# A change to a kernel

A Trainium2 kernel in raw Bass. Each change is traced through the code before it is run; then its result is given, and at the end why.

## The reference

~~~python
import numpy as np
import jax
import jax.numpy as jnp
def _softmax(x, axis=-1):
    return jax.nn.softmax(x, axis=axis)
def _gelu(x):
    return jax.nn.gelu(x, approximate=True)
def _silu(x):
    return jax.nn.silu(x)
def _sigmoid(x):
    return jax.nn.sigmoid(x)
def _layernorm(x, axis=-1, eps=1e-05):
    m = jnp.mean(x, axis=axis, keepdims=True)
    v = jnp.var(x, axis=axis, keepdims=True)
    return (x - m) / jnp.sqrt(v + eps)
def _scatter_add(tgt, idx, src, axis=0):
    return tgt.at[idx].add(src)
def _segment_sum(src, seg, n):
    return jax.ops.segment_sum(src, seg, n)
kernel_name = 'mk_gnn_preln_d2_gnn_r8_2a121a'
def setup_inputs(seed: int=0):
    np.random.seed(seed)
    _w = jnp.asarray
    def _rec_inputs():
        import jax
        import jax.numpy as jnp
        _gk = jax.random.key(seed)
        x = -6.415e-05 + 1 * jax.random.normal(jax.random.fold_in(_gk, 1), (1250, 512), jnp.float32)
        src = jax.random.randint(jax.random.fold_in(_gk, 2), (40000,), 0, 1250, jnp.int32)
        dst = jax.random.randint(jax.random.fold_in(_gk, 3), (40000,), 0, 1250, jnp.int32)
        _o = jnp.argsort(dst, stable=True)
        src = src[_o]
        dst = dst[_o]
        edge_attr_64 = 0.000279952 + 1.00013 * jax.random.normal(jax.random.fold_in(_gk, 12), (40000, 64), jnp.float32)
        edge_weight = jax.random.uniform(jax.random.fold_in(_gk, 14), (40000,), jnp.float32, 0.0, 0.999999)
        return (x, src, dst, edge_attr_64, edge_weight)
    x, src, dst, edge_attr_64, edge_weight = _rec_inputs()
    def _L0_gnn_setup():
        import jax, jax.numpy as jnp
        import numpy as np
        N_NODES = 2500
        N_EDGES = 40000
        HIDDEN = 512
        EDGE_DIM = 64
        LN_EPS = 1e-05
        def mish(x):
            return x * jnp.tanh(jax.nn.softplus(x))
        key = jax.random.key(seed)
        ks = jax.random.split(key, 8)
        s = lambda fan_in: 1.0 / np.sqrt(fan_in)
        return {'x': jax.random.normal(ks[0], (N_NODES, HIDDEN), dtype=jnp.float32), 'edge_index': jax.random.randint(ks[1], (2, N_EDGES), 0, N_NODES, dtype=jnp.int64), 'edge_attr': jax.random.normal(ks[2], (N_EDGES, EDGE_DIM), dtype=jnp.float32), 'W1': jax.random.normal(ks[3], (2 * HIDDEN + EDGE_DIM, HIDDEN), dtype=jnp.float32) * s(2 * HIDDEN + EDGE_DIM), 'b1': jnp.zeros((HIDDEN,), dtype=jnp.float32), 'W2': jax.random.normal(ks[4], (HIDDEN, HIDDEN), dtype=jnp.float32) * s(HIDDEN), 'b2': jnp.zeros((HIDDEN,), dtype=jnp.float32), 'W3': jax.random.normal(ks[5], (2 * HIDDEN, HIDDEN), dtype=jnp.float32) * s(2 * HIDDEN), 'b3': jnp.zeros((HIDDEN,), dtype=jnp.float32), 'W4': jax.random.normal(ks[6], (HIDDEN, HIDDEN), dtype=jnp.float32) * s(HIDDEN), 'b4': jnp.zeros((HIDDEN,), dtype=jnp.float32), 'gamma': jnp.ones((HIDDEN,), dtype=jnp.float32), 'beta': jnp.zeros((HIDDEN,), dtype=jnp.float32)}
    _L0_gnn_all = _L0_gnn_setup()
    _L0_gnn_in = {k: v for k, v in _L0_gnn_all.items() if k in ('W1', 'b1', 'W2', 'b2', 'W3', 'b3', 'W4', 'b4', 'gamma', 'beta')}
    del _L0_gnn_all
    def _L1_gnn_setup():
        import jax, jax.numpy as jnp
        import numpy as np
        N_NODES = 12500
        N_EDGES = 400000
        IN_F = 512
        OUT_F = 512
        RANK = 64
        key = jax.random.key(seed)
        ks = jax.random.split(key, 8)
        inp = jax.random.normal(ks[0], (N_NODES, IN_F), dtype=jnp.float32)
        U = jax.random.normal(ks[1], (IN_F, RANK), dtype=jnp.float32) / np.sqrt(IN_F)
        s = jax.random.uniform(ks[2], (RANK,), dtype=jnp.float32)
        Vt = jax.random.normal(ks[3], (RANK, OUT_F), dtype=jnp.float32) / np.sqrt(RANK)
        bias = jax.random.normal(ks[4], (OUT_F,), dtype=jnp.float32) * 0.01
        edge_row = jax.random.randint(ks[5], (N_EDGES,), 0, N_NODES, dtype=jnp.int64 if jax.config.jax_enable_x64 else jnp.int32)
        edge_col = jax.random.randint(ks[6], (N_EDGES,), 0, N_NODES, dtype=jnp.int64 if jax.config.jax_enable_x64 else jnp.int32)
        edge_val = jax.random.uniform(ks[7], (N_EDGES,), dtype=jnp.float32)
        return {'input': inp, 'U': U, 's': s, 'Vt': Vt, 'bias': bias, 'edge_row': edge_row, 'edge_col': edge_col, 'edge_val': edge_val}
    _L1_gnn_all = _L1_gnn_setup()
    _L1_gnn_in = {k: v for k, v in _L1_gnn_all.items() if k in ('U', 's', 'Vt', 'bias')}
    del _L1_gnn_all
    return {'x': x, 'src': src, 'dst': dst, 'edge_attr_64': edge_attr_64, 'edge_weight': edge_weight, 'L0_gnn_W1': _L0_gnn_in['W1'], 'L0_gnn_b1': _L0_gnn_in['b1'], 'L0_gnn_W2': _L0_gnn_in['W2'], 'L0_gnn_b2': _L0_gnn_in['b2'], 'L0_gnn_W3': _L0_gnn_in['W3'], 'L0_gnn_b3': _L0_gnn_in['b3'], 'L0_gnn_W4': _L0_gnn_in['W4'], 'L0_gnn_b4': _L0_gnn_in['b4'], 'L0_gnn_gamma': _L0_gnn_in['gamma'], 'L0_gnn_beta': _L0_gnn_in['beta'], 'L1_gnn_U': _L1_gnn_in['U'], 'L1_gnn_s': _L1_gnn_in['s'], 'L1_gnn_Vt': _L1_gnn_in['Vt'], 'L1_gnn_bias': _L1_gnn_in['bias']}
def reference(x, src, dst, edge_attr_64, edge_weight, L0_gnn_W1, L0_gnn_b1, L0_gnn_W2, L0_gnn_b2, L0_gnn_W3, L0_gnn_b3, L0_gnn_W4, L0_gnn_b4, L0_gnn_gamma, L0_gnn_beta, L1_gnn_U, L1_gnn_s, L1_gnn_Vt, L1_gnn_bias):
    import jax
    import jax.numpy as jnp
    def _L0_gnn_ref(x, edge_index, edge_attr, W1, b1, W2, b2, W3, b3, W4, b4, gamma, beta):
        import jax, jax.numpy as jnp
        import numpy as np
        N_NODES = 2500
        N_EDGES = 40000
        HIDDEN = 512
        EDGE_DIM = 64
        LN_EPS = 1e-05
        def mish(x):
            return x * jnp.tanh(jax.nn.softplus(x))
        src, dst = (edge_index[0], edge_index[1])
        edge_feat = jnp.concatenate([x[src], x[dst], edge_attr], axis=-1)
        h = mish(edge_feat @ W1 + b1)
        messages = mish(h @ W2 + b2)
        agg = jax.ops.segment_sum(messages, dst, num_segments=x.shape[0])
        u = mish(jnp.concatenate([x, agg], axis=-1) @ W3 + b3)
        out = u @ W4 + b4
        y = x + out
        mu = jnp.mean(y, axis=-1, keepdims=True)
        var = jnp.mean(jnp.square(y - mu), axis=-1, keepdims=True)
        return (y - mu) * jax.lax.rsqrt(var + LN_EPS) * gamma + beta
    def _L1_gnn_ref(input, U, s, Vt, bias, edge_row, edge_col, edge_val):
        import jax, jax.numpy as jnp
        import numpy as np
        N_NODES = 12500
        N_EDGES = 400000
        IN_F = 512
        OUT_F = 512
        RANK = 64
        support = input @ U * s
        support = support @ Vt
        gathered = support[edge_col] * edge_val[:, None]
        output = jax.ops.segment_sum(gathered, edge_row, num_segments=input.shape[0])
        output = output + bias
        return jax.nn.relu(output)
    edge_index = jnp.stack([src, dst])
    h = jnp.maximum(_layernorm(x, axis=-1), 0.0)
    x = x + _L0_gnn_ref(h, edge_index, edge_attr_64, L0_gnn_W1, L0_gnn_b1, L0_gnn_W2, L0_gnn_b2, L0_gnn_W3, L0_gnn_b3, L0_gnn_W4, L0_gnn_b4, L0_gnn_gamma, L0_gnn_beta)
    h = jnp.maximum(_layernorm(x, axis=-1), 0.0)
    x = x + _L1_gnn_ref(h, L1_gnn_U, L1_gnn_s, L1_gnn_Vt, L1_gnn_bias, src, dst, edge_weight)
    return x
_drawn_inputs = setup_inputs
def setup_inputs(seed=0):
    import zlib
    import numpy as np
    out = dict(_drawn_inputs(seed))
    spreads = {'L0_gnn_b1': (0.0, 0.1),
     'L0_gnn_b2': (0.0, 0.1),
     'L0_gnn_b3': (0.0, 0.73),
     'L0_gnn_b4': (0.0, 0.51),
     'L0_gnn_gamma': (1.0, 0.2),
     'L0_gnn_beta': (0.0, 0.1)}
    factors = {'L1_gnn_bias': 35.785}
    for name, (base, spread) in spreads.items():
        noise = np.random.default_rng([zlib.crc32(name.encode()), seed]).standard_normal(out[name].shape)
        drawn = base * np.exp(spread * noise) if base else spread * noise
        out[name] = jnp.asarray(drawn.astype(out[name].dtype))
    for name, factor in factors.items():
        out[name] = (out[name] * factor).astype(out[name].dtype)
    return out
~~~

## The kernel

This version passes the check below. Parts that the changes do not touch are left out, as marked.

~~~python
import concourse.bass as bass
from concourse import mybir
from concourse.alu_op_type import AluOpType as ALU
from contextlib import ExitStack
F32 = mybir.dt.float32
F32R = mybir.dt.float32r
I32 = mybir.dt.int32
ACT = mybir.ActivationFunctionType
AX = mybir.AxisListType
P = 128
H = 512
KC = H // P
N = 1250
NCH = -(-N // P)
NP = NCH * P
NTAIL = N - (NCH - 1) * P
E = 40000
SUB = 4
G = SUB * P
NG = -(-E // G)
FULL = E // G
ETAIL = E - FULL * G
ED = 64
R = 64
WIN = 32
LN_EPS = 1e-5
XMAX = 20.0
SQ = 2.0 ** 32
LNSQ = 32 * 0.6931471805599453
HALF = [(0, 64), (64, 128)]
ZERO_DMAS = 5
M_EARLY = 6
BATCH = [(0, 5), (5, NCH)]
NBLK = [(0, 512), (512, 512), (1024, 256)]
NPAIR = N // 2 + 1
Q = 4
QC = NP // Q
HALFN = NP // 2
EQ = 8
EC = NP // EQ
EWIN = 16
KEYS = EQ * EWIN
HSUB = SUB // 2
SBLK = [(0, HALFN // 2), (HALFN // 2, NPAIR - HALFN // 2)]
BLK = [range(0, 4), range(4, 8), range(8, NCH)]
NB = len(BLK)
MSPLIT = [2, 4, 4]
EARLY = [64, 75]
class At:
    def __init__(self, reg, const):
        self.reg, self.const = reg, const
    def __add__(self, n):
        return At(self.reg, self.const + n)
    def val(self, mult=1, add=0):
        c = self.const * mult + add
        return c if self.reg is None else self.reg * (2 * SUB * mult) + c
    def group(self, mult=1, add=0):
        c = self.const // SUB * mult + add
        return c if self.reg is None else self.reg * (2 * mult) + c
    def pair(self, mult, add=0):
        c = self.const // (2 * SUB) * mult + add
        return c if self.reg is None else self.reg * mult + c
    @property
    def j(self):
        return self.const % SUB
    @property
    def par(self):
        return self.const // SUB % 2
    def has(self, n):
        return self.reg is not None or 0 <= self.const < n
def slots(eng, first, head, tail, last, step):
    for s in range(first, head):
        step(At(None, s))
    with eng.Fori(head // (2 * SUB), tail // (2 * SUB)) as i:
        for k in range(2 * SUB):
            step(At(i, k))
    for s in range(tail, last):
        step(At(None, s))
class Work:
    def __init__(self):
        self.of = {}
    def on(self, engine):
        def keep(program):
            self.of[engine] = program
        return keep
# ... lines 86 to 97 stand in the diff
        @blk.sync
        def _(e):
            run("sync", e)
        @blk.gpsimd
        def _(e):
            run("gpsimd", e)
        @blk.scalar
        def _(e):
            run("scalar", e)
        @blk.vector
        def _(e):
            run("vector", e)
        @blk.tensor
        def _(e):
            run("tensor", e)
class Chain:
    def __init__(self, s, s_gather, s_go):
        self.s, self.s_gather, self.s_go = s, s_gather, s_go
        self.n = self.g = 0
    def run(self, engine, e, steps, t=0):
        total_n = sum(by for who, by, _ in steps if who != "gather")
        total_g = sum(by for who, by, _ in steps if who == "gather")
        n, g, after_gather = self.n, self.g, False
        for who, by, step in steps:
            gather = who == "gather"
            if who == engine or (gather and engine == "gpsimd"):
                if after_gather:
                    e.wait_ge(self.s_gather, t * total_g + g)
                elif not (isinstance(t, int) and t * total_n + n == 0):
                    e.wait_ge(self.s, t * total_n + n)
                if gather:
                    e.sem_inc(self.s_go, 1)
                step(e, self.s_gather if gather else self.s)
            if gather:
                g += by
            else:
                n += by
            after_gather = gather
    def done(self, steps, times=1):
        self.n += times * sum(by for who, by, _ in steps if who != "gather")
        self.g += times * sum(by for who, by, _ in steps if who == "gather")
class Line:
    def __init__(self, sem):
        self.sem, self.n = sem, 0
    def inc(self, ins, by=1):
        ins.then_inc(self.sem, by)
        self.n += by
        return self.n
def gnn_two_layers(nc, x, src_idx, dst_rows, src_cols, dst_cols, eaT, ew_cols, W1, b1, W2, b2, W3, b3, W4, b4,
                   gamma, beta, U, sv, Vt, bias, out):
    ctx = ExitStack()
    names = set()
    def sem(name):
        assert name not in names
        names.add(name)
        return ctx.enter_context(nc.semaphore(name))
    def scope():
        st = ExitStack()
        return (st, lambda n, s, d=F32: st.enter_context(nc.sbuf_tensor(n, s, d)),
                lambda n, s=(P, 512): st.enter_context(nc.psum_tensor(n, list(s), F32)))
    def twice(sb, name, shape):
        st, sb_raw, _ = scope()
        with st:
            raw = sb_raw(name + "_raw", shape)
        return raw, sb(name, shape, F32R)
    def dram(name, shape, dt=F32):
        return nc.dram_tensor(name, shape, dt, kind="Internal").ap()
    def row_bcast(ap, n, parts):
        return ap.rearrange("(a n) -> a n", a=1).to_broadcast([parts, n])
    A_d = dram("A_tab", (NP, H))
    Bh_d = dram("Bh_tab", (NP, H))
    Bl_d = dram("Bl_tab", (NP, H))
    agg_d = dram("agg_tab", (NP, H))
    Sh_d = dram("Sh_tab", (NP, R))
    Sl_d = dram("Sl_tab", (NP, R))
    win_d = dram("win_tab", (NG, 4))
    M_d = dram("M_tab", (NP * EQ, EC))
    with ctx:
        pst, sb, _ = scope()
        ctx.enter_context(pst)
        ident = sb("ident", [P, P])
        iota_w = sb("iota_w", [P, WIN])
# ... lines 180 to 192 left out
        ev = [sb(f"ev{i}", [2 * WIN, H]) for i in range(2)]
# ... lines 194 to 273 left out
        def zero_m(e, i, landed):
            e.dma_start(M_d[i * P * EQ:(i + 1) * P * EQ, :].rearrange("(p r b) n -> p r (b n)", p=P, b=2),
                        zero[:, 0:2 * EC].rearrange("p (r n) -> p r n", r=1).to_broadcast([P, EQ // 2, 2 * EC]))\
             .then_inc(landed, 16)
# ... lines 278 to 283 left out
        with st:
# ... lines 285 to 297 left out
            span = sb1("span", [NG, 3])
            far = sb1("far", [1, 4])
            iota_i = sb1("iota_i", [P, WIN], I32)
# ... lines 301 to 337 left out
            with nc.Block() as blk:
# ... lines 339 to 364 left out
                def _(e):
# ... lines 366 to 394 left out
                    def windows():
# ... lines 396 to 399 left out
                        c_v.inc(e.tensor_reduce(span[:, 2:3], mx[:], AX.X, ALU.max))
                        link(e.tensor_scalar(win[:, 2:4], win[:, 2:4], float(NP - EWIN), None, ALU.min))
                        c_v.inc(e.scalar_tensor_tensor(span[:, 0:2], mx[:], float(WIN - EWIN), win[:, 2:4], ALU.add, ALU.subtract))
                        link(e.tensor_reduce(win[:, 0:1], win[:, 2:4], AX.X, ALU.min))
                        link(e.tensor_scalar(win[:, 0:1], win[:, 0:1], float(NP - WIN), None, ALU.min))
                        link(e.tensor_tensor(span[:, 2:3], span[:, 2:3], win[:, 0:1], ALU.subtract))
                        link(e.tensor_reduce(win[:, 1:2], span[:], AX.X, ALU.max))
                        v["win"] = c_v.n
                        c_v.inc(e.tensor_copy(dcol[:], dcoli[:]))
                    def iotas():
# ... lines 410 to 414 left out
                        link(e.tensor_scalar(iop_i[:], iop_i[:], WIN - 1, None, ALU.bitwise_and))
# ... lines 416 to 473 left out
                def _(e):
                    c_g.inc(e.memset(ident[:], 0.0))
                    c_g.inc(e.iota(iota_i[:], pattern=[[1, WIN]], base=0, channel_multiplier=0))
# ... lines 477 to 486 left out
                    for i in range(2):
                        e.wait_ge(c_tr, ZERO_DMAS + i + 3)
                        zero_m(e, i, q_z)
# ... lines 490 to 496 left out
                    for i in range(2, M_EARLY):
                        e.wait_ge(c_B, 2 * i)
                        zero_m(e, i, q_z)
# ... lines 500 to 613 left out
def edge_narrow(work, scope, sem, k):
# ... lines 615 to 620 left out
    load_v3, zero_m = k["load_v3"], k["zero_m"]
# ... lines 622 to 646 left out
    with st:
# ... lines 648 to 655 left out
        oh = [sb(f"oh{i}", [P, SUB, WIN]) for i in range(2)]
# ... lines 657 to 696 left out
        def _(e):
            def loads(u):
# ... lines 699 to 708 left out
                b = e.value_load(base_i[0:1, bass.ds(u.group(3), 1)], min_val=0, max_val=NP - WIN)
                wait(e, s_pre, u.val(1, -4))
                e.dma_start(eaW1[p][0:32, :].bitcast(F32), Bh_d[bass.ds(b, WIN), :]).then_inc(q_win[p], 16)
                e.dma_start(eaW1[p][32:64, :].bitcast(F32), Bl_d[bass.ds(b, WIN), :]).then_inc(q_win[p], 16)
# ... lines 713 to 727 left out
        def _(e):
# ... lines 729 to 746 left out
            def base(u):
                return e.value_load(base_i[0:1, bass.ds(u.group(3), 1)], min_val=0, max_val=NP - WIN)
            def accumulate(u, a, b):
# ... lines 750 to 754 left out
                e.dma_start(agg_d[bass.ds(b, WIN), :], ev[u.par][a * WIN:(a + 1) * WIN, :], accum_op=ALU.add)\
# ... lines 756 to 765 left out
            def step(s):
# ... lines 767 to 777 left out
                if q.j == 1 and q.has(4 * FULL):
                    if q.reg is None and q.const == 1:
                        e.wait_ge(q_z, 16 * (ZERO_DMAS + M_EARLY))
                    held[0] = base(q)
                    accumulate(q, 0, held[0])
                if s.j in ADJ_LAG:
                    lag, half = ADJ_LAG[s.j]
                    if (s + -lag).has(4 * FULL):
                        if half == 0 and s.reg is None and s.const == lag:
                            e.wait_ge(q_z, 16 * (ZERO_DMAS + M_EARLY))
                            e.wait_ge(q_zlate, 16 * (NCH - M_EARLY))
# ... lines 789 to 800 left out
        def _(e):
# ... lines 802 to 836 left out
            def seg(u):
# ... lines 838 to 843 left out
                for j in range(n):
                    m = e.matmul(bs[j * WIN:(j + 1) * WIN, :], oh[p][0:r, j, :], tm[(first.const + j) % MBUF][0:r, :],
# ... lines 846 to 864 left out
        def _(e):
# ... lines 866 to 898 left out
            def evac(u):
                e.wait_ge(s_seg, u.group(1, 1))
                wait(e, q_acc, u.group(16 * ACCS, -16 * ACCS))
                e.activation(ev[u.par][:], bs[0:ACCS * WIN, :], ACT.Copy).then_inc(a_ev, 1)
# ... lines 903 to 919 left out
            for i in range(M_EARLY, NCH):
                zero_m(e, i, q_zlate)
            slots(e, FIRST, LOOP0, LOOP1, LAST, step)
        @work.on("vector")
        def _(e):
# ... lines 925 to 937 left out
            def onehot(u):
                n = 1 if tail(u) else SUB
                wait(e, s_seg, u.group(1, -1))
                e.tensor_tensor(oh[u.par][:, 0:n, :],
                                iota_w[:].rearrange("p (s w) -> p s w", s=1).to_broadcast([P, n, WIN]),
                                drel[:, bass.ds(u.val(), n)].rearrange("p (s w) -> p s w", w=1).to_broadcast([P, n, WIN]),
# ... lines 944 to 975 left out
                e.scalar_tensor_tensor(khl[i][0:r, :, :],
                                       iota_k[0:r, :].rearrange("p (a k) -> p a k", a=1).to_broadcast([r, 2, KEYS]),
                                       kcol[0:r, c],
                                       wcol_hl[0:r, c, :].rearrange("p a (h k) -> p (a h) k", k=1).bitcast(F32)
                                       .to_broadcast([r, 2, KEYS]), ALU.is_equal, ALU.mult).then_inc(v_adj, 1)
            def evac(u):
                n = ACCS * WIN
                if tail(u):
                    e.wait_ge(s_seg, u.group(1, 1))
                    wait(e, q_acc, u.group(16 * ACCS, -16 * ACCS))
                    e.tensor_copy(ev[u.par][0:WIN, :], bs[0:WIN, :]).then_inc(s_ev, 1)
                    return
                e.wait_ge(a_ev, u.group(1, 1))
                e.tensor_tensor(ev[u.par][:], bs[n:2 * n, :], ev[u.par][:], ALU.add).then_inc(s_ev, 1)
            def step(s):
                u, m, v, f = s + DVE_PRE, s + -DVE_MSG, s + PRE_AHEAD, s + -(DVE_MSG + 1)
                if v.reg is None and v.const <= SUB:
                    if v.const in (0, 2):
                        square(v)
                        square(v + 1)
                    if v.const in (1, 3):
                        for w in (v + -1, v):
                            pre(w, 0)
                            pre(w, 1)
                    if v.const == SUB:
                        square(v)
                else:
                    if u.has(PRES):
                        pre(u, 0)
                    if v.has(PRES):
                        square(v)
                    if u.has(PRES):
                        pre(u, 1)
                for k in range(3):
                    g = s + PREP_AHEAD[k]
                    if g.j == 0 and g.has(4 * NG):
                        prep(g, k)
                if s.reg is None and s.const == -PREP_AHEAD[2]:
                    for j in range(SUB):
                        e.tensor_copy(bm[j][:, :], b2b[:]).then_inc(v_bias, 1)
                if (s + ADJ_AHEAD).has(MSGS):
                    adjacency(s + ADJ_AHEAD)
                if f.has(MSGS - SUB):
                    bias(f)
                if m.has(MSGS):
                    msg(m)
                h = s + -ONE_LAG
                if h.j == 0 and h.has(MSGS):
                    onehot(h)
                q = s + -(EV_LAG + 2)
                if q.j == 0 and q.has(MSGS):
                    evac(q)
                if s.reg is None and s.const == MSGS - 3:
                    split_w3x(e)
            slots(e, FIRST, LOOP0, LOOP1, LAST, step)
def edge_general(work, scope, sem, k):
    A_d, Bh_d, Bl_d, agg_d, eaT, src_cols, dst_cols, W1, W2, b2, dcol, ident, row_bcast = (
        k[n] for n in ("A_d", "Bh_d", "Bl_d", "agg_d", "eaT", "src_cols", "dst_cols", "W1", "W2", "b2", "dcol",
                       "ident", "row_bcast"))
    q_z, load_w3, load_ag, split_w3x, xpart, s_fin, s_agg = (
        k[n] for n in ("q_z", "load_w3", "load_ag", "split_w3x", "xpart", "s_fin", "s_agg"))
    load_v3, zero_m = k["load_v3"], k["zero_m"]
    st, sb, ps = scope()
    with st:
        idx_all = sb("g_idx_all", [P, 2, NG * SUB], I32)
        idx = sb("g_idx", [P, 2], I32)
        xa = sb("g_xa", [P, H])
        xb = sb("g_xb", [P, 2, H])
        ea = sb("g_ea", [ED, P])
        we = sb("g_we", [ED, H])
        w2 = sb("g_w2", [P, KC, H])
        b2b = sb("g_b2b", [P, H])
        rho = sb("g_rho", [P, H])
        t = sb("g_t", [P, H])
        tT = sb("g_tT", [P, KC, P])
        iota_i = sb("g_iota_i", [P, NP], I32)
        iota_n = sb("g_iota_n", [P, NP])
        oh = sb("g_oh", [P, NP])
        agg = sb("g_agg", [P, NCH, H])
        px, pT = ps("g_px"), ps("g_pT")
# ... lines 1056 to 1061 stand in the diff
            return lambda e, s: op(e)(*args, **kw).then_inc(s, 1)
        def mish():
            act = lambda e: e.activation
            return [("scalar", 1, one(act, rho[:], xa[:], ACT.Exp)),
                    ("scalar", 1, one(act, rho[:], rho[:], ACT.Square, bias=SQ, scale=SQ)),
                    ("scalar", 1, one(act, rho[:], rho[:], ACT.Ln, bias=0.5, scale=0.5 / (SQ * SQ))),
                    ("scalar", 1, one(act, rho[:], rho[:], ACT.Exp, scale=-1.0)),
                    ("vector", 1, one(lambda e: e.scalar_tensor_tensor, t[:], rho[:], 1.0, xa[:], ALU.subtract, ALU.mult))]
        def setup(e, s):
            e.wait_ge(q_k, 5 * 16)
            e.tensor_copy(iota_n[:], iota_i[:]).then_inc(s, 1)
            e.tensor_scalar(w2[:], w2[:], -1.0, None, ALU.mult).then_inc(s, 1)
            e.memset(agg[:], 0.0).then_inc(s, 1)
            e.memset(xa[:], 0.0).then_inc(s, 1)
        start = [("gpsimd", 1, one(lambda e: e.iota, iota_i[:], pattern=[[1, NP]], base=0, channel_multiplier=0)),
                 ("vector", 4, setup)]
        def subtile(i, r):
            def copy_idx(e, s):
                e.tensor_copy(idx[:], idx_all[:, :, bass.ds(i, 1)].rearrange("p a b -> p (a b)")).then_inc(s, 1)
            def gather(e, s):
                for dst, tab, col in ((xa[0:r, :], A_d, 0), (xb[0:r, 0, :], Bh_d, 1), (xb[0:r, 1, :], Bl_d, 1)):
                    e.indirect_dma_start(out=dst, out_offset=None, in_=tab, in_offset=bass.IndirectOffsetOnAxis(
                        ap=idx[0:r, col:col + 1], axis=0)).then_inc(s, 16)
            def load_ea(e, s):
                e.dma_start(ea[:, 0:r], eaT[:, bass.ds(i * P, r)]).then_inc(s, 16)
            def transposes(e, s):
                for c in range(KC):
                    last = e.transpose(pT[:, c * P:(c + 1) * P], t[:, c * P:(c + 1) * P], ident[:])
                last.then_inc(s, 1)
            def messages(e, s):
                for c in range(KC):
                    last = e.matmul(px[:, :], tT[:, c, :], w2[:, c, :], start=c == 0, stop=c == KC - 1)
                last.then_inc(s, 1)
            def products(half):
                def step(e, s):
                    for n in range(NCH // 2):
                        c = half * (NCH // 2) + n
                        last = e.matmul(pa[n][:, :], oh[0:r, c * P:(c + 1) * P], t[0:r, :], start=True, stop=True)
                    last.then_inc(s, 1)
                return step
            def adds(half):
                def step(e, s):
                    for n in range(NCH // 2):
                        c = half * (NCH // 2) + n
                        e.tensor_tensor(agg[:, c, :], agg[:, c, :], pa[n][:, :], ALU.add).then_inc(s, 1)
                return step
            tt = lambda e: e.tensor_tensor
            return [("vector", 1, copy_idx),
                    ("gather", 48, gather),
                    ("sync", 16, load_ea),
                    ("tensor", 1, one(lambda e: e.matmul, px[0:r, :], ea[:, 0:r], we[:], start=True, stop=True)),
                    ("vector", 1, one(tt, xa[0:r, :], xa[0:r, :], xb[0:r, 0, :], ALU.add)),
                    ("vector", 1, one(tt, xa[0:r, :], xa[0:r, :], xb[0:r, 1, :], ALU.add)),
                    ("vector", 1, one(tt, xa[0:r, :], xa[0:r, :], px[0:r, :], ALU.add)),
                    *mish(),
                    ("tensor", 1, transposes),
                    ("scalar", 1, one(lambda e: e.activation, tT[:].rearrange("p k n -> p (k n)"), pT[:, :], ACT.Copy)),
                    ("tensor", 1, messages),
                    ("vector", 1, one(tt, xa[:], px[:, :], b2b[:], ALU.add)),
                    *mish(),
                    ("vector", 1, one(lambda e: e.tensor_scalar, oh[:], iota_n[:], dcol[:, bass.ds(i, 1)], None, ALU.is_equal)),
                    ("tensor", 1, products(0)), ("vector", NCH // 2, adds(0)),
                    ("tensor", 1, products(1)), ("vector", NCH // 2, adds(1))]
        def program(engine, e):
            chain.n = chain.g = 0
            chain.run(engine, e, start)
            chain.done(start)
            with e.Fori(0, SUB * FULL) as i:
                chain.run(engine, e, subtile(i, P), i)
            chain.done(subtile(0, P), SUB * FULL)
            chain.run(engine, e, subtile(SUB * FULL, ETAIL))
            chain.done(subtile(0, P))
        @work.on("sync")
        def _(e):
            e.dma_start(idx_all[:, 0, :], src_cols).then_inc(q_k, 16)
            e.dma_start(idx_all[:, 1, :], dst_cols).then_inc(q_k, 16)
            e.dma_start(we[:], W1[2 * H:2 * H + ED, :]).then_inc(q_k, 16)
            e.dma_start(w2[:], W2.rearrange("(c p) n -> p c n", p=P)).then_inc(q_k, 16)
            e.dma_start(b2b[:], row_bcast(b2, H, P)).then_inc(q_k, 16)
            load_w3(e)
            load_v3(e)
            program("sync", e)
            e.wait_ge(chain.s, chain.n)
# ... lines 1145 to 1150 stand in the diff
        def _(e):
            program("gpsimd", e)
            e.wait_ge(s_out, 1)
# ... lines 1154 to 1159 stand in the diff
            program("vector", e)
            split_w3x(e)
        @work.on("tensor")
        def _(e):
            program("tensor", e)
            e.wait_ge(s_out, 1)
            e.sem_inc(s_fin, 1)
            for f in (0, 1):
                xpart(e, 0, f)
def node_stage(work, scope, sem, k):
    ident, iota_p, nTh, nTl, x1, S, sel, ag, q_ag = (
        k[n] for n in ("ident", "iota_p", "nTh", "nTl", "x1", "S", "sel", "ag", "q_ag"))
    x, b3, b4, W3, W4, rstd0, nmr0, M_d, Mb, VV, bhl, sums = (
        k[n] for n in ("x", "b3", "b4", "W3", "W4", "rstd", "nmr", "M_d", "Mb", "VV", "bhl", "sums"))
    gamma, beta, U, sv, Vt, bias, row_bcast, newton = (
        k[n] for n in ("gamma", "beta", "U", "sv", "Vt", "bias", "row_bcast", "newton"))
    pu, pt, po, xpart, load_ag, s_fin, s_agg, s_t, s_sum, q_v, s_bhl = (
        k[n] for n in ("pu", "pt", "po", "xpart", "load_ag", "s_fin", "s_agg", "s_t", "s_sum", "q_v", "s_bhl"))
    V3raw, V3l, q_v3 = (k[n] for n in ("V3raw", "V3l", "q_v3"))
    NORMS = [(0, 0), (1, 0), (0, 1), (1, 1), (0, 2), (1, 2), (0, 3), (1, 3), (0, 4), (1, 4)]
    st, sb, _ = scope()
    with st:
        Ma = sb("Ma", [P, MSPLIT[0], Q * QC])
        W4h = sb("W4h", [P, KC, H], F32R)
        W4raw, W4l = k["twice"](sb, "W4l", [P, KC, H])
        Us = sb("Us", [P, KC, R])
        b3hl = sb("b3hl", [64, H], F32R)
        mask = sb("mask", [P, 1])
        gab = sb("gab", [P, H])
        svb = sb("svb", [P, R])
        st_late, sb_late, _ = scope()
        with st_late:
            Mc = sb_late("Mc", [P, MSPLIT[2], Q * QC])
        V3h = sb("V3h", [P, KC, H], F32R)
        aTh = sb("aTh", [P, KC, 4 * P], F32R)
        aTl = sb("aTl", [P, KC, 4 * P], F32R)
        xb1, uTh = k["twice"](sb, "uTh", [P, KC, 4 * P])
        st_late, sb_late, _ = scope()
        with st_late:
            h2T = [sb_late(f"h2T{i}", [P, KC, P]) for i in range(2)]
        uTl = sb("uTl", [P, KC, 4 * P], F32R)
        hb = sb("hb", [P, 4, H])
        xb = sb("xb", [P, 4, H])
        rho = [sb(f"rho{i}", [P, H]) for i in range(2)]
        um = [sb(f"um{i}", [P, H]) for i in range(2)]
        stats = sb("stats3", [P, 2, NCH, 6])
        mv = sb("mv3", [P, 2, NCH, 2])
        var = sb("var3", [P, 2, NCH])
        lnv = sb("lnv3", [P, 2, NCH])
        rstd = sb("rstd3", [P, 2, NCH])
        nmr = sb("nmr3", [P, NCH])
        tmp = sb("tmp3", [P, 2])
        q_b = sem("n_b")
        q_c = sem("n_c")
        q_w4 = sem("n_w4")
        q_bias = sem("n_bias")
        q_x = [sem(f"n_xl{b}") for b in range(NB)]
        q_m = [sem(f"n_m{i}") for i in range(NCH)]
        s_v3h = sem("n_v3h")
        s_v3l = sem("n_v3l")
        s_w4h = sem("n_w4h")
        s_w4l = sem("n_w4l")
        s_b3 = sem("n_b3")
        s_tr = sem("n_tr")
        s_ah = sem("n_ah")
        s_al = sem("n_al")
        s_u = sem("n_u")
        s_cap = sem("n_cap")
        s_rho = sem("n_rho")
        s_hi = sem("n_hi")
        s_lo = sem("n_lo")
        s_o = sem("n_o")
        s_hr = sem("n_hr")
        q_hb = [sem(f"n_hb{b}") for b in range(NB)]
        q_xb = [sem(f"n_xb{b}") for b in range(NB)]
        s_ln = sem("n_ln")
        s_var = sem("n_var")
        s_r = sem("n_r")
        s_nm = sem("n_nm")
        s_h2 = sem("n_h2")
# ... lines 1240 to 1913 left out
~~~

## The check

Each version is built for the chip and then run in the instruction-level simulator with its race detector on. The run must end, and the outputs must be finite and agree with the reference within bounds. A version can fail by a data race, a semaphore race, a deadlock, NaN or inf, wrong values, a read of memory that it has not written, or a refusal by the build. The simulator fills memory that was never written with NaN and refuses most reads of bytes that still belong to an earlier tile. The race detector takes semaphore waits and drains, with what follows from them, as order. Queue order serves between TensorE's matmuls and transposes, except in the row-tile case below; on another engine it does not order a compute instruction's write after an earlier compute instruction's read, whatever the distance. It also counts as data races, when nothing orders them, two engines on one PSUM bank and 32-partition quadrant, reads included; two matmuls from different row tiles of one tiling mode into one bank and quadrant; and two Pool instructions in which different Q7 cores both read or both write the same 16 partitions, the cores being counted from each operand's start partition. A wait on an engine's compute instruction covers its earlier compute instructions. Most reads of SBUF or PSUM bytes last written under another tensor's name are refused, padding included.

## Change 1, to the kernel above

~~~diff
--- before.py
+++ after.py
@@ -86,12 +86,12 @@
 def stages(nc, wide_i, edge_narrow, edge_general, node, conv_general, final):
     def run(engine, e):
         span = e.value_load(wide_i[0:1, 0:1], min_val=0, max_val=NP)
-        with e.If(span < WIN):
+        with e.If(span < 0):
             edge_narrow.of[engine](e)
         with e.Else():
             edge_general.of[engine](e)
         node.of[engine](e)
-        with e.If(span > WIN - 1):
+        with e.If(span > -1):
             conv_general.of[engine](e)
         final.of[engine](e)
     with nc.Block() as blk:
@@ -1056,6 +1056,7 @@
         pa = [ps(f"g_pa{i}") for i in range(NCH // 2)]
         q_k = sem("g_k")
         q_agg = sem("g_out")
+        q_zrest = sem("g_zrest")
         s_out = sem("g_done")
         chain = Chain(sem("g_s"), sem("g_ga"), sem("g_go"))
         def one(op, *args, **kw):
@@ -1145,6 +1146,7 @@
             e.wait_ge(q_z, 16 * (ZERO_DMAS + M_EARLY))
             e.dma_start(agg_d.rearrange("(c p) n -> p c n", p=P), agg[:]).then_inc(q_agg, 16)
             e.wait_ge(q_agg, 16)
+            e.wait_ge(q_zrest, 16 * (NCH - M_EARLY))
             e.sem_inc(s_out, 1)
             load_ag(e, 0)
         @work.on("gpsimd")
@@ -1154,6 +1156,8 @@
             e.sem_inc(s_agg, 1)
         @work.on("scalar")
         def _(e):
+            for i in range(M_EARLY, NCH):
+                zero_m(e, i, q_zrest)
             program("scalar", e)
         @work.on("vector")
         def _(e):
~~~

### Trace

1. The diff, in order.
 - `stages`: the tests become `span < 0` and `span > -1`. They choose between `edge_narrow` and `edge_general`, and gate `conv_general`.
 - `edge_general`: a new semaphore, `q_zrest`.
 - Sync program: a wait for `16 * (NCH - M_EARLY)` on it, before `s_out`.
 - Scalar program: `zero_m` for i in `range(M_EARLY, NCH)`, before `program`; this reads `zero` and writes `M_d`.

2. Branches. `span` is loaded with `min_val=0`, so `span < 0` is false and the Else runs. `span > -1` is true if the compare is signed; the printed lines do not show its lowering, and the Trainium skill does not say. Every engine evaluates the same test, so all five enter the same branches. The narrow path is dead; the general path must stand by itself.

3. Constants. NCH=10, NP=1280, FULL=78, ETAIL=64, NG=79. The loop runs i=0..311, and the tail is i=312 with r=64. `eaT` columns end at 39936+64=40000, in range. `idx_all` has 316 columns, so column 312 exists.

4. Do the chain counts agree? `start` adds 1+4=5. A subtile has 1+16+1+3+5+1+1+1+1+5+1+1+5+1+5=48 on `s`, and 48 on `s_gather`. At i=0 `copy_idx` waits for 5, at i=156 for 7493, at i=311 for 14933. After the loop `chain.n` is 14981; the tail brings it to 15029, which sync awaits. `load_ea` waits for gathers at 48i+48, and in the tail at 15024, the full sum. The counts meet, with no increment missing.

5. Can a partial DMA count satisfy a wait? The three gathers share `s_gather`, but the only wait asks for all 48. `load_ea` adds 16 to `s` while every other step waits for the total after it. The DMA page of the Trainium skill says only the full count means landed, and that is what is awaited. `q_k` is awaited at 80, all five of its loads. `s_go` is never awaited.

6. Data order inside a subtile. Each step waits for its predecessor's increment, so `idx` is rewritten only after gathers land. `px` is read by VectorE before `messages` and the next edge product write it. `pa[0..4]` are read by five `adds(0)`, all counted before `products(1)`. Transposes into `pT` and products end with an increment on the last TensorE instruction, which covers earlier ones. No two engines meet on a PSUM bank here.

7. Unwritten bytes? The last full subtile writes `xa` whole (`px` plus `b2b`), so rows 64..127 in the tail are finite. The gathers fill 64 rows, and `px[0:r]` is written for those rows before its read. `messages` writes all 128 rows of `px`; products use only `oh[0:r]` and `t[0:r]`. `agg` is memset before its first add. This closes.

8. Arithmetic. The four activations give 2/((1+e^x)^2+1), and `(rho-1)*x` is -mish(x). `w2` is negated, so the second pre-activation is right. `agg` then holds the negative sum; whether the node stage expects that sign is in left-out lines. No printed line contradicts it.

9. `M_d`. Before the change, on the general path only chunks 0..5 were zeroed, by the setup block through `q_z`. Now i=6..9 adds 4*16=64 on `q_zrest`, and sync waits for 64. It has also waited for q_z at 16*11=176. Only then come `s_out`, `s_agg` and `s_fin`. Any `M_d` load behind those sees zeros everywhere. The chunks are disjoint: rows i*1024 to (i+1)*1024.

10. Could the added DMAs deadlock? They have no wait in front and stand ahead of ScalarE's chain program. Sync's wait comes after `program("sync", e)`. No cycle.

11. Is `zero` still intact then? Its allocation is left out. `edge_narrow` issues the same `zero_m` calls from ScalarE at its start, so the buffer is meant to outlive the setup block; whether a `g_` buffer overlaps it is unseen.

12. `agg_d`. Its write follows the `q_z` wait, and `q_agg` at 16 precedes `load_ag` and `s_out`. Ordered.

13. Weighing. The printed chain is ordered and complete, and the one visible hole, the late chunks of `M_d`, is filled and awaited. Residual risks are the left-out `conv_general` and `final`, the negative compare, and the place of `zero`. The riskiest new access is `zero_m(e, i, q_zrest)` into `M_d`, closed by `e.wait_ge(q_zrest, 16 * (NCH - M_EARLY))`. The forecast is a pass, slower than before.

Verdict before the run: it passes the check (chance of passing: 66 in 100).

### Result

The version passed the check.

## Why change 1 passed

A near version produced NaN or inf:

~~~text
NonfiniteError: M_tab has 163840 nan elements, 100%
~~~

From that version to this one:

~~~diff
--- before.py
+++ after.py
@@ -1057,4 +1057,5 @@
         q_k = sem("g_k")
         q_agg = sem("g_out")
+        q_zrest = sem("g_zrest")
         s_out = sem("g_done")
         chain = Chain(sem("g_s"), sem("g_ga"), sem("g_go"))
@@ -1146,4 +1147,5 @@
             e.dma_start(agg_d.rearrange("(c p) n -> p c n", p=P), agg[:]).then_inc(q_agg, 16)
             e.wait_ge(q_agg, 16)
+            e.wait_ge(q_zrest, 16 * (NCH - M_EARLY))
             e.sem_inc(s_out, 1)
             load_ag(e, 0)
@@ -1155,4 +1157,6 @@
         @work.on("scalar")
         def _(e):
+            for i in range(M_EARLY, NCH):
+                zero_m(e, i, q_zrest)
             program("scalar", e)
         @work.on("vector")
~~~

The easiest break is `M_tab`. The change sends every engine to `edge_general`, so the `zero_m` calls of `edge_narrow` for `range(M_EARLY, NCH)` no longer run. The setup block zeroes only chunks 0 to 5.

The added ScalarE loop writes chunks 6 to 9 and raises `q_zrest` by 4*16 = 64. Sync then runs `e.wait_ge(q_zrest, 16 * (NCH - M_EARLY))`, which is 64, before `e.sem_inc(s_out, 1)`. GpSimd's `s_agg` and TensorE's `s_fin` both follow `s_out`.

The near version lacks exactly the semaphore, loop and wait. Its message counts 163840 NaN elements, 100%. One chunk is `P * EQ` = 1024 rows of `EC` = 160, which is 163840, so the message fits a read of one whole unzeroed chunk, likely one of 6 to 9; the reader itself is left out. It also indicates that the Else branch ran, since the narrow program would have zeroed those chunks.

The deciding rule comes from the check and the message: memory never written holds NaN. That 64 means all four DMAs landed is the DMA page's full-count rule. The kernel before the change was protected by `edge_narrow`'s own `zero_m` loop and its `q_zlate` wait. A version with the loop but no wait was not run.

On a chip. No chip run of this version is shown, and a pass in the simulator leaves that open.

The trace in hindsight. The forecast was right, and step 9 decided it: the late chunks of `M_d` are written on `q_zrest` and awaited before `s_out`. The recount agrees: 48 per subtile on `s`, 14981 after the loop, 15029 at the end, 15024 on `s_gather`, 176 on `q_z`.

Steps 2, 8 and 11 rested partly on left-out or unprinted matters. The pass settles step 8's sign and step 11's `zero` buffer for this run. The near message supports step 2's reading that `span < 0` takes the Else branch. Neither result shows separately how `span > -1` is lowered.

To carry over. When a branch test is changed so that another path always runs, list the buffer initialisation done only in the abandoned path, and check that the new path issues it and awaits its full DMA count before releasing the shared later stage.
